# A change to a kernel

A Trainium2 kernel in raw Bass. Each change is traced through the code before it is run; then its result is given, and at the end why.

## The inputs

From the reference program:

~~~python
kernel_name = 'mk_xattn_seq_d4_seqx_r8_403a2b'
~~~

The reference program's inputs, by name, type and shape:

~~~text
x: float32 [4, 256, 256]
ctx_1024: float32 [4, 256, 128]
pos_1xS: int32 [1, 256]
mask_BxS2_bk0: bool [4, 256]
mask_BxS_ik0: int32 [4, 256]
L0_xattn_ln_q_g: float32 [256]
L0_xattn_ln_q_b: float32 [256]
L0_xattn_Wq: float32 [256, 1024]
L0_xattn_Wkv: float32 [128, 2048]
L0_xattn_Wo: float32 [1024, 256]
L0_xattn_attn_gate: float32 [1]
L0_xattn_ln_ff_g: float32 [256]
L0_xattn_ln_ff_b: float32 [256]
L0_xattn_W1: float32 [256, 1024]
L0_xattn_W2: float32 [1024, 256]
L0_xattn_ff_gate: float32 [1]
L1_xattn_ln_in_w: float32 [256]
L1_xattn_ln_post_attn_w: float32 [256]
L1_xattn_ln_post_cross_w: float32 [256]
L1_xattn_v_qkv: float32 [256, 768]
L1_xattn_l_qkv: float32 [256, 768]
L1_xattn_v_dense: float32 [256, 256]
L1_xattn_l_dense: float32 [256, 256]
L1_xattn_cq_w: float32 [256, 128]
L1_xattn_ckv_w: float32 [128, 256]
L1_xattn_cdense_w: float32 [128, 256]
L1_xattn_v_gate: float32 [256, 688]
L1_xattn_v_up: float32 [256, 688]
L1_xattn_v_down: float32 [688, 256]
L1_xattn_l_gate: float32 [256, 688]
L1_xattn_l_up: float32 [256, 688]
L1_xattn_l_down: float32 [688, 256]
L2_xattn_W_mem: float32 [256, 128]
L2_xattn_W_gate: float32 [256, 512]
L2_xattn_b_gate: float32 [256]
L2_xattn_norm_w: float32 [256]
L3_xattn_ln_q_g: float32 [256]
L3_xattn_ln_q_b: float32 [256]
L3_xattn_Wq: float32 [256, 1024]
L3_xattn_Wkv: float32 [128, 2048]
L3_xattn_Wo: float32 [1024, 256]
L3_xattn_attn_gate: float32 [1]
L3_xattn_ln_ff_g: float32 [256]
L3_xattn_ln_ff_b: float32 [256]
L3_xattn_W1: float32 [256, 1024]
L3_xattn_W2: float32 [1024, 256]
L3_xattn_ff_gate: float32 [1]
~~~

## The kernel

This version passes the check below. Parts that the changes do not touch are left out, as marked.

~~~python
from contextlib import ExitStack
import numpy as np
import concourse.bass as bass
from concourse import mybir
F32 = mybir.dt.float32
F32R = mybir.dt.float32r
I32 = mybir.dt.int32
U8 = mybir.dt.uint8
ALU = mybir.AluOpType
ACT = mybir.ActivationFunctionType
AX_X = mybir.AxisListType.X
P = 128
B, T, D = 4, 256, 256
TT, KD = T // P, D // P
DC = 128
SLOTS = 2
ITERS = B // SLOTS
H = 16
XD, INNER = 64, 1024
KI = INNER // P
FF = 1024
SD = D // H
CD = DC // H
MLP = 688
MT = -(-MLP // P)
# ... lines 26 to 30 left out
PROBS, PTS, SMALL, MASKED = 4, 8, 8, 2
LAG_T, LAG_O = 3, 5
PHASES = {0: "x", 1: "self", 2: "cross", 3: "mem", 4: "x"}
def schedule():
    order = []
    def each(kind, phase, n=1):
# ... lines 37 to 46 stand in the diff
                order.append(("probs", phase, *items[i - 1]))
            if 0 <= i - LAG_T < len(items):
                order.append(("probsT", phase, *items[i - LAG_T]))
# ... lines 50 to 112 stand in the diff
def head_of(phase, i):
    kind = PHASES[phase]
# ... lines 115 to 118 left out
    return i
def values_bank(phase, s, b):
# ... lines 121 to 130 stand in the diff
        key = (kind, phase, s, i)
        if kind == "values":
# ... lines 133 to 139 stand in the diff
        if kind != "values":
            filled_before[unit[key][0]] += 1
            fills[key] = filled_before[unit[key][0]]
    nth, seen = {}, {}
    for step in order:
        seen[step[0]] = seen.get(step[0], 0) + 1
        nth[step] = seen[step[0]]
    with ExitStack() as ctx:
        top = [-(-nc.sbuf_base // 64) * 64]
        def place(name, shape, dtype=F32, at=None):
            size = int(np.prod(shape[1:])) * (1 if dtype == U8 else 4)
            offset = top[0] if at is None else at
            if at is None:
                top[0] += -(-size // 64) * 64
                assert top[0] <= nc.sbuf_usable_end, (name, top[0])
            tensor = nc.alloc_sbuf_tensor_at(name, list(shape), dtype, offset=offset)
            return tensor.ap() if hasattr(tensor, "ap") else tensor
# ... lines 157 to 161 left out
        KB = 1024
# ... lines 163 to 166 left out
        w_1 = place("w_1", [P, KD, FF], at=w_ff)
        w_2 = place("w_2", [P, KI, D], at=w_ff + KD * FF * 4)
# ... lines 169 to 173 left out
        w_ckv = place("w_ckv", [P, 2 * DC])
        w_cdense = place("w_cdense", [P, D])
        w_gate = place("w_gate", [P, 2 * KD, D])
        w_memT = place("w_memT", [P, D])
        ident = place("ident", [P, P])
        causal = place("causal", [P, 2 * P])
        iota = place("iota", [P, TT])
        gains = place("gains", [P, 22])
        rot = place("rot", [P, TT, 2, 2, SD])
# ... lines 183 to 190 stand in the diff
        x, h, hT, ctxT, kmem, vmem = [], [], [], [], [], []
        qT, kT, v, g_act, qs, ks, qc, kc, vs, vc, sg, acts, slot_at = ([] for _ in range(13))
        for s in range(SLOTS):
# ... lines 194 to 204 left out
            g_act.append(place(f"g_act{s}", [P, KI, T], at=big))
# ... lines 206 to 212 stand in the diff
            acts.append(place(f"acts{s}", [P, 2, MT, T], at=big + 6 * KB))
        ctx_in_sb = [h[s] for s in range(SLOTS)]
        masked = place("masked", [P, MASKED, TT, T])
        probs_at = region(PROBS * TT * T * 4)
        probs = place("probs", [P, PROBS, TT, T], at=probs_at)
        probsT_at = region(PTS * 2 * T * 4)
        probsT = place("probsT", [P, PTS, 2 * T], at=probsT_at)
# ... lines 220 to 226 left out
        q_tmp = place("q_tmp", [P, 2, H, 4, SD], at=probsT_at)
# ... lines 228 to 244 stand in the diff
        mz = [place(f"mz{s}", [P, TT, D], at=qT_at[s] + 2 * KB) for s in range(SLOTS)]
        mg = [place(f"mg{s}", [P, TT, D], at=qT_at[s] + 4 * KB) for s in range(SLOTS)]
        bank = [ctx.enter_context(nc.psum_tensor(f"bank{i}", [P, 512], F32)) for i in range(8)]
        def sem(name):
            return ctx.enter_context(nc.semaphore(name))
# ... lines 250 to 255 left out
        h_ready = sem("h_ready")
        var_ready = sem("var_ready")
        rstd_ready = sem("rstd_ready")
        stack_ready = sem("stack_ready")
# ... lines 260 to 293 stand in the diff
        def wait_filled(eng, key):
            eng.wait_ge(filled[unit[key][0]], fills[key])
# ... lines 296 to 298 left out
        def wait_free(pe, key):
# ... lines 300 to 306 stand in the diff
            return nth[("scores", phase, s, hd)] - 1
        def by_no():
            return {head_no(p_, s_, i_): (p_, s_, i_) for k_, p_, s_, i_ in order if k_ == "scores"}
# ... lines 310 to 315 stand in the diff
            def load_attention(layer, done):
                sp.dma_start(w_kv[:, :], xw[layer]["Wkv"]).then_inc(done, 16)
                sp.dma_start(w_q[:, :, :], xw[layer]["Wq"].rearrange("(k p) n -> p k n", p=P)).then_inc(done, 16)
                sp.dma_start(w_o[:, :, :], xw[layer]["Wo"].rearrange("(k p) n -> p k n", p=P)).then_inc(done, 16)
            def load_ff(layer, done):
                sp.dma_start(w_1[:, :, :], xw[layer]["W1"].rearrange("(k p) n -> p k n", p=P)).then_inc(done, 16)
                sp.dma_start(w_2[:, :, :], xw[layer]["W2"].rearrange("(k p) n -> p k n", p=P)).then_inc(done, 16)
            def load_mlp(done):
                for n, w in enumerate(("v_gate", "l_gate", "v_up", "l_up")):
                    sp.dma_start(w_gu[:, n, :, :], l1[w].rearrange("(k p) n -> p k n", p=P)).then_inc(done, 16)
                for n, w in enumerate(("v_down", "l_down")):
                    full = (MT - 1) * P
# ... lines 328 to 358 stand in the diff
                load_mlp(mlp_loaded)
                wait_filled(sp, ("down", 5, SLOTS - 1, 0))
                load_ff(3, ff3_loaded)
# ... lines 362 to 397 stand in the diff
                    before = n - RINGS["scores"][1]
# ... lines 399 to 514 left out
            with pe.Fori(0, ITERS) as it:
                for step in order:
# ... lines 517 to 521 left out
                    elif kind == "values":
# ... lines 523 to 529 stand in the diff
                            wait_drained(pe, ("down", 5, s, 0))
                            src = x[s]
# ... lines 532 to 559 left out
                    elif kind == "ff1":
# ... lines 561 to 570 stand in the diff
                        for u in range(4):
                            wait_drained(pe, ("ff1", phase, s, u))
# ... lines 573 to 584 left out
                    elif kind == "stackT":
                        if phase == 1:
# ... lines 587 to 592 left out
                            else:
                                tiles = [k_tmp[:, buf, 8 * (u - 2) + 2 * j:8 * (u - 2) + 2 * j + 2, :, :, :] for j in range(4)]
                        else:
                            t, which = i % TT, i // TT
# ... lines 597 to 605 stand in the diff
                            wait_drained(pe, ("O", 1, s, g))
# ... lines 607 to 612 stand in the diff
                        products(step, [(tok(t), [(hT[s][:, 0, k, tok(t)], w_cq[:, k, :]) for k in range(KD)])
# ... lines 614 to 625 left out
                    elif kind == "down":
                        pe.wait_ge(acts_ready, nth[("gateup", 5, s, MT - 1)])
                        rows = [slice(0, P if m < MT - 1 else MLAST) for m in range(MT)]
                        products(step, [(wide(t), [(acts[s][rows[m], e, m, tok(t)], w_down[rows[m], e, m, :])
# ... lines 630 to 635 stand in the diff
                    elif kind == "mgate":
                        wait_drained(pe, ("mctxT", 3, s, 0))
# ... lines 638 to 642 left out
        def _(act):
            def copy(dst, src, scale=1.0):
                return nc.scalar.activation(dst, src, ACT.Copy, scale=scale)
            def by_k(w):
                return w.rearrange("(k p) n -> p k n", p=P)
# ... lines 648 to 668 stand in the diff
                    if kind == "ctxT":
# ... lines 670 to 675 stand in the diff
                        copy(kT[s][:, 2 * i:2 * i + 2, :], src[:, :].rearrange("p (k t) -> p k t", k=2)).then_inc(free, 1)
                    elif kind == "qproj":
                        copy(qT[s][:, 2 * i:2 * i + 2, :], src[:, :].rearrange("p (k t) -> p k t", k=2),
                             -float(XD) ** -0.5).then_inc(free, 1)
                    elif kind == "ff1":
                        nc.scalar.activation(g_act[s][:, 2 * i:2 * i + 2, :], src[:, :].rearrange("p (k t) -> p k t", k=2),
# ... lines 682 to 688 stand in the diff
                        copy(pairs[:, :, 3 * SD:4 * SD], halves[:, :, 1, :]).then_inc(free, 1)
# ... lines 690 to 722 left out
                    elif kind == "probsT":
                        n, cols = head_no(phase, s, i), 3 * P if PHASES[phase] == "self" else 2 * T
                        if n >= PTS:
                            p_, s_, i_ = head_at[n - PTS]
                            act.wait_ge(values_done, nth[("values", p_, s_, i_ // min(4, heads_of(p_)))])
                        wait_filled(act, step)
# ... lines 729 to 735 stand in the diff
        def _(pool):
            nc.gpsimd.memset(half[:, :], -0.5).then_inc(setup_pool, 1)
            pool.wait_ge(setup_pool, 1)
            with pool.Fori(0, ITERS) as it:
                for step in order:
                    kind, phase, s, i = step
                    if kind in ("norm", "fuse"):
                        pool.wait_ge(var_ready, root_no[step])
# ... lines 744 to 751 stand in the diff
        def _(dve):
            steps = [0]
            def then(ins):
                steps[0] += 1
                ins.then_inc(dve_step, 1)
                dve.wait_ge(dve_step, steps[0])
# ... lines 758 to 768 left out
            setup_then(ts(pos_n[:, :], pos_f[:, :], 0.0, float(T - 1), ALU.max, ALU.min))
# ... lines 770 to 781 stand in the diff
                for t in range(TT):
# ... lines 783 to 791 left out
            def statistics(s, src):
                for t in range(TT):
                    last = nc.vector.bn_stats(stats[:, s, t, :], src[:, t, :])
# ... lines 795 to 801 stand in the diff
                tt(expert[:, :, 0, 0:T - 1], eq[:, :, 0:T - 1], eq[:, :, 1:T], ALU.mult)
                then(nc.vector.memset(expert[:, :, 0, T - 1:T], 0.0))
                then(ts(expert[:, :, 1, :], expert[:, :, 0, :], -1.0, 1.0, ALU.mult, ALU.add))
                for step in order:
                    kind, phase, s, i = step
                    what = PHASES.get(phase)
# ... lines 808 to 817 stand in the diff
                        rms = phase in (1, 2, 5)
                        statistics(s, x[s])
                        root(s, step, rms)
                        for t in range(TT):
                            if rms:
                                last = ts(h[s][:, t, :], x[s][:, t, :], rstd[:, s, t:t + 1], None, ALU.mult)
                            else:
# ... lines 825 to 848 stand in the diff
                        if n >= SMALL:
# ... lines 850 to 909 left out
                    elif kind == "rotary":
# ... lines 911 to 935 left out
                        tt(k_tmp[:, buf, :, :, 1, :], k2, k_tmp[:, buf, :, :, 0, :], ALU.subtract).then_inc(stack_ready, 1)
# ... lines 937 to 955 stand in the diff
                                vals = both[:, t, 1, :, :].rearrange("p (a c) d -> p a c d", c=4)
                                last = copy(heads[:, :, c, CD * c:CD * c + CD], vals[:, :, c, :])
                        last.then_inc(drained[unit[ckv][0]], 1)
# ... lines 959 to 973 stand in the diff
                        ins = tt(sg[s][rows, i, :], src[rows, T:2 * T], sg[s][rows, i, :], ALU.mult)
                        ins.then_inc(free, 1)
# ... lines 976 to 978 left out
                        last.then_inc(acts_ready, 1)
# ... lines 980 to 1004 stand in the diff
    causal[:, P:] = np.triu(np.full((P, P), NEG, f), 1)
# ... lines 1006 to 1009 left out
    rot = np.concatenate([rows * f(-float(SD) ** -0.5), rows], -1).astype(f)
    iota = np.arange(T, dtype=f).reshape(TT, P).T.copy()
    return {"ident": np.eye(P, dtype=f), "causal": causal, "iota": iota, "rot": rot}
def kernel(**inputs):
# ... lines 1014 to 1017 left out
    def feed(name, a):
        a = np.ascontiguousarray(a)
        arrays[name] = a
        return nc.dram_tensor(name, a.shape, mybir.dt.from_np(a.dtype), kind="ExternalInput").ap()
    x = feed("x", inputs["x"])
    ctx = feed("ctx", inputs["ctx_1024"])
    pos = feed("pos", inputs["pos_1xS"])
    media = feed("media_mask", inputs["mask_BxS2_bk0"])
# ... lines 1026 to 1034 stand in the diff
~~~

## The check

Each version is built for the chip and then run in the instruction-level simulator with its race detector on. The run must end, and the outputs must be finite and agree with the reference within bounds. A version can fail by a data race, a semaphore race, a deadlock, NaN or inf, wrong values, a read of memory that it has not written, or a refusal by the build. The simulator fills memory that was never written with NaN and refuses most reads of bytes that still belong to an earlier tile.

## Change 1, to the kernel above

~~~diff
--- before.py
+++ after.py
@@ -37,10 +37,12 @@
         for s in range(SLOTS):
             for i in range(n):
                 order.append((kind, phase, s, i))
-    def attention(phase, heads):
+    def attention(phase, heads, filler=()):
         items = [(s, h) for s in range(SLOTS) for h in range(heads)]
         batch = min(4, heads)
         for i in range(len(items) + LAG_O + batch):
+            if i == len(items):
+                order.extend(filler)
             if i < len(items):
                 order.append(("scores", phase, *items[i]))
             if 0 <= i - 1 < len(items):
@@ -50,63 +52,81 @@
             o = i - LAG_O
             if 0 <= o < len(items) and o % batch == batch - 1:
                 order.append(("values", phase, items[o][0], items[o][1] // batch))
+    def step(kind, phase, s, i=0):
+        order.append((kind, phase, s, i))
+    def run(kind, phase, s, n, first=0):
+        order.extend((kind, phase, s, i) for i in range(first, n))
+    def onward(last, last_phase, phase, filler=()):
+        step(last, last_phase, 0)
+        step("norm", phase, 0)
+        step(last, last_phase, 1)
+        order.extend(filler)
+        step("hT", phase, 0)
+        step("norm", phase, 1)
+    def feed_forward(phase):
+        run("ff1", phase, 0, 2)
+        step("hT", phase, 1)
+        run("ff1", phase, 0, 4, 2)
+        run("ff1", phase, 1, 4)
     each("ctxT", 0)
-    for phase in (0, 4):
-        if phase == 4:
-            each("norm", 1)
-            each("hT", 1)
-            tiles = [(s, t) for s in range(SLOTS) for t in range(TT)]
-            for n in range(len(tiles) + 1):
-                if n < len(tiles):
-                    order.append(("qk", 1, *tiles[n]))
-                    order.append(("v", 1, *tiles[n]))
-                    order.append(("rotary", 1, *tiles[n]))
-                if n:
-                    s, t = tiles[n - 1]
-                    order.extend(("stackT", 1, s, 4 * t + u) for u in range(4))
-            attention(1, H)
-            for s in range(SLOTS):
-                order.append(("out", 1, s, 0))
-                order.append(("norm", 2, s, 0))
-            for s in range(SLOTS):
-                order.append(("ckv", 2, s, 0))
-            for s in range(SLOTS):
-                order.append(("ksplit", 2, s, 0))
-                order.extend(("stackT", 2, s, t) for t in range(TT))
-            each("hT", 2)
-            each("cq", 2)
-            for s in range(SLOTS):
-                order.append(("qsplit", 2, s, 0))
-                order.extend(("stackT", 2, s, TT + t) for t in range(TT))
-            attention(2, H)
-            for s in range(SLOTS):
-                order.append(("out", 2, s, 0))
-                order.append(("norm", 5, s, 0))
-            each("mem", 3, 2)
-            for s in range(SLOTS):
-                order.append(("hT", 5, s, 0))
-                order.extend(("gateup", 5, s, i) for i in range(MT))
-            each("down", 5)
-            each("hT", 3)
-            attention(3, 1)
-            each("mctxT", 3)
-            each("mgate", 3)
-            each("fuse", 3)
-        each("norm", phase)
-        for s in range(SLOTS):
-            order.extend(("kproj", phase, s, i) for i in range(4))
-            order.extend(("vproj", phase, s, i) for i in range(4))
-        for s in range(SLOTS):
-            order.append(("hT", phase, s, 0))
-            order.extend(("qproj", phase, s, i) for i in range(4))
-        attention(phase, H)
-        for s in range(SLOTS):
-            order.append(("out", phase, s, 0))
-            order.append(("norm", phase + 6, s, 0))
-        for s in range(SLOTS):
-            order.append(("hT", phase + 6, s, 0))
-            order.extend(("ff1", phase + 6, s, i) for i in range(4))
-        each("ff2", phase + 6)
+    each("norm", 0)
+    for s in range(SLOTS):
+        run("kproj", 0, s, 4)
+        run("vproj", 0, s, 4)
+    for s in range(SLOTS):
+        step("hT", 0, s)
+        run("qproj", 0, s, 4)
+    attention(0, H)
+    onward("out", 0, 6, [("ckv", 2, s, 0) for s in range(SLOTS)])
+    each("ksplit", 2)
+    feed_forward(6)
+    for s in range(SLOTS):
+        run("stackT", 2, s, TT)
+    onward("ff2", 6, 1)
+    tiles = [(s, t) for s in range(SLOTS) for t in range(TT)]
+    for n in range(len(tiles) + 1):
+        if n == 1:
+            step("hT", 1, 1)
+        if n < len(tiles):
+            for kind in ("qk", "v", "rotary"):
+                step(kind, 1, *tiles[n])
+        if n:
+            s, t = tiles[n - 1]
+            run("stackT", 1, s, 4 * t + 4, 4 * t)
+    attention(1, H)
+    onward("out", 1, 2)
+    step("cq", 2, 0)
+    step("qsplit", 2, 0)
+    step("hT", 2, 1)
+    step("cq", 2, 1)
+    step("qsplit", 2, 1)
+    for s in range(SLOTS):
+        run("stackT", 2, s, 2 * TT, TT)
+    attention(2, H)
+    onward("out", 2, 5, [("mem", 3, s, i) for s in range(SLOTS) for i in range(2)])
+    run("gateup", 5, 0, 2)
+    step("hT", 5, 1)
+    run("gateup", 5, 0, MT, 2)
+    run("gateup", 5, 1, MT)
+    each("down", 5)
+    each("hT", 3)
+    attention(3, 1, [("kproj", 4, 0, i) for i in range(4)])
+    each("mctxT", 3)
+    run("vproj", 4, 0, 4)
+    each("mgate", 3)
+    step("fuse", 3, 0)
+    step("norm", 4, 0)
+    run("kproj", 4, 1, 4)
+    step("fuse", 3, 1)
+    step("norm", 4, 1)
+    run("vproj", 4, 1, 4)
+    for s in range(SLOTS):
+        step("hT", 4, s)
+        run("qproj", 4, s, 4)
+    attention(4, H)
+    onward("out", 4, 10)
+    feed_forward(10)
+    each("ff2", 10)
     return order
 RING_OF = {"scores": "scores", "probsT": "probsT"}
 NO_BANK = {"norm", "rotary", "ksplit", "qsplit", "probs", "fuse"}
@@ -121,10 +141,11 @@
     per = {"x": 1, "self": 2, "cross": 4, "mem": 1}[PHASES[phase]]
     return ("O", phase, s, b // per), b % per == 0, b % per == per - 1
 def fused_layers(
-    nc, x_in, ctx_in, pos_in, media_mask_in, expert_mask_in, xw, l1, l2, consts, out,
+    nc, x_in, ctx_in, pos_in, media_mask_in, expert_mask_in, gains_in, gates_in, fusion_rows_in, xw, l1, l2, consts, out,
 ):
     order = schedule()
     unit, used, fills, filled_before = {}, {r: 0 for r in RINGS}, {}, [0] * 8
+    others = 0
     for kind, phase, s, i in order:
         if kind in NO_BANK:
             continue
@@ -133,7 +154,10 @@
             key, opens, _ = values_bank(phase, s, i)
             if not opens:
                 continue
-        ring = RING_OF.get(kind, "main")
+        ring = RING_OF.get(kind)
+        if ring is None:
+            ring = "main" if kind == "values" or others % 5 in (0, 2, 4) else "probsT"
+            others += kind != "values"
         first, banks = RINGS[ring]
         unit[key] = (first + used[ring] % banks, used[ring] // banks)
         used[ring] += 1
@@ -183,8 +207,7 @@
         half = place("half", [P, TT])
         gates = place("gates", [P, 4])
         gates_raw = place("gates_raw", [P, 4])
-        b_gate = place("b_gate", [P, D])
-        norm_w = place("norm_w", [P, D])
+        fusion_rows = place("fusion_rows", [P, 2, D])
         expert = place("expert", [P, SLOTS, 2, T])
         media = place("media", [P, SLOTS, T])
         media_raw = place("media_raw", [P, SLOTS, T], U8)
@@ -206,7 +229,7 @@
             qs.append(place(f"qs{s}", [P, 8, T], F32R, at=big))
             ks.append(place(f"ks{s}", [P, 8, T], F32R, at=big + 8 * KB))
             qc.append(place(f"qc{s}", [P, 4, T], F32R, at=big))
-            kc.append(place(f"kc{s}", [P, 4, T], F32R, at=big + 8 * KB))
+            kc.append(place(f"kc{s}", [P, 4, T], F32R))
             vs.append(place(f"vs{s}", [P, TT, H, 32], at=big + 16 * KB))
             vc.append(place(f"vc{s}", [P, TT, H, 32], at=big + 20 * KB))
             sg.append(place(f"sg{s}", [P, MT, T], at=big))
@@ -228,17 +251,14 @@
         k_tmp = place("k_tmp", [P, 2, H, 2, 2, SD], at=probsT_at + 8 * KB)
         rot_a = place("rot_a", [P, 2, H, SD], at=probs_at)
         rot_b = place("rot_b", [P, 2, H, SD], at=probs_at + 2 * KB)
-        qc_tmp = place("qc_tmp", [P, TT * H, 4, CD], at=probsT_at)
-        kc_tmp = place("kc_tmp", [P, TT * H, 2, 2, CD], at=probsT_at + 4 * KB)
-        qc_raw = place("qc_raw", [P, TT * H, CD], at=probsT_at + 8 * KB)
+        qc_tmp = place("qc_tmp", [P, SLOTS, TT * H, 4, CD], at=probsT_at)
+        kc_tmp = place("kc_tmp", [P, SLOTS, TT * H, 2, 2, CD], at=probsT_at + 8 * KB)
+        qc_raw = place("qc_raw", [P, SLOTS, TT * H, CD], at=probs_at + 4 * KB)
         pos_raw = place("pos_raw", [P, T], I32, at=probsT_at)
         pos_f = place("pos_f", [P, T], at=probsT_at + KB)
         pos_n = place("pos_n", [P, T], at=probsT_at + 2 * KB)
         onehot = place("onehot", [P, TT, T], at=probsT_at + 3 * KB)
         rot_tab = place("rot_tab", [P, TT, 64], at=probsT_at + 5 * KB)
-        wmem_raw = place("wmem_raw", [P, KD, DC], at=probsT_at + 6 * KB)
-        gain_rows = place("gain_rows", [22, P], at=probsT_at + 7 * KB)
-        wgate_raw = place("wgate_raw", [P, KD, 2 * D], at=probsT_at + 8 * KB)
         expert_raw = place("expert_raw", [P, SLOTS, T], I32)
         qT_at = [slot_at[s] for s in range(SLOTS)]
         mctx = [place(f"mctx{s}", [P, TT, D], at=qT_at[s]) for s in range(SLOTS)]
@@ -260,34 +280,37 @@
         split_ready = sem("split_ready")
         silu_ready = sem("silu_ready")
         acts_ready = sem("acts_ready")
-        mgate_exp = sem("mgate_exp")
-        v_zeroed = sem("v_zeroed")
+        mgate_ready = sem("mgate_ready")
+        vs_zeroed = sem("vs_zeroed")
+        vc_zeroed = sem("vc_zeroed")
         dve_step = sem("dve_step")
-        x_loaded = sem("x_loaded")
-        ctx_loaded = sem("ctx_loaded")
-        masks_loaded = sem("masks_loaded")
+        ff0_loaded = sem("ff0_loaded")
         attn3_loaded = sem("attn3_loaded")
         mlp_loaded = sem("mlp_loaded")
         ff3_loaded = sem("ff3_loaded")
-        out_stored = sem("out_stored")
         engines_done = sem("engines_done")
         per_iteration = [s.num for s in (
             *filled, *drained, negmax_ready, exp_ready, probs_ready, values_done, h_ready, var_ready,
-            rstd_ready, stack_ready, split_ready, silu_ready, acts_ready, mgate_exp, v_zeroed, dve_step,
-            x_loaded, ctx_loaded, masks_loaded, attn3_loaded, mlp_loaded,
-            ff3_loaded, out_stored, engines_done)]
+            rstd_ready, stack_ready, split_ready, silu_ready, acts_ready, mgate_ready, vs_zeroed, vc_zeroed, dve_step,
+            ff0_loaded, attn3_loaded, mlp_loaded, ff3_loaded, engines_done)]
         assert per_iteration == list(range(per_iteration[0], per_iteration[0] + len(per_iteration)))
         iteration_open = sem("iteration_open")
+        ident_loaded = sem("ident_loaded")
+        ctx_loaded = sem("ctx_loaded")
+        x_loaded = sem("x_loaded")
+        masks_loaded = sem("masks_loaded")
         attn0_loaded = sem("attn0_loaded")
-        ff0_loaded = sem("ff0_loaded")
+        out_stored = sem("out_stored")
+        ckv_loaded = sem("ckv_loaded")
         l1_loaded = sem("l1_loaded")
         params_loaded = sem("params_loaded")
+        late_loaded = sem("late_loaded")
         setup_pe = sem("setup_pe")
         setup_dve = sem("setup_dve")
         setup_act = sem("setup_act")
         setup_pool = sem("setup_pool")
         setup_step = sem("setup_step")
-        ATTN_DMAS, FF_DMAS, MLP_DMAS, L1_DMAS, PARAM_DMAS = 3, 2, 4 + 2 * 2, 7, 7 + 11 + 4 + 2
+        ATTN_DMAS, FF_DMAS, MLP_DMAS, L1_DMAS, PARAM_DMAS, LATE_DMAS = 3, 2, 4 + 2 * 2, 6, 5, 4
         GAIN = {0: 0, 6: 4, 4: 8, 10: 12, 1: 16, 5: 18, 2: 20}
         def bank_of(key):
             return bank[unit[key][0]]
@@ -300,7 +323,7 @@
             b, n = unit[key]
             if n:
                 pe.wait_ge(drained[b], n)
-        unit_kinds_act = {"ctxT", "kproj", "qproj", "ff1", "v", "stackT", "mem", "gateup", "mctxT"}
+        unit_kinds_act = {"ctxT", "kproj", "vproj", "qproj", "ff1", "v", "stackT", "mem", "gateup", "mctxT"}
         def heads_of(phase):
             return 1 if PHASES[phase] == "mem" else H
         def head_no(phase, s, hd):
@@ -310,6 +333,7 @@
         head_at = by_no()
         split_no = {step: n + 1 for n, step in enumerate(st for st in order if st[0] in ("ksplit", "qsplit"))}
         root_no = {step: n + 1 for n, step in enumerate(st for st in order if st[0] in ("norm", "fuse"))}
+        SETUP_BANK = 0
         block = ctx.enter_context(nc.Block())
         @block.sync
         def _(sp):
@@ -328,31 +352,30 @@
                     sp.dma_start(w_down[:, n, 0:MT - 1, :],
                                  l1[w][0:full, :].rearrange("(k p) n -> p k n", p=P)).then_inc(done, 16)
                     sp.dma_start(w_down[0:MLAST, n, MT - 1, :], l1[w][full:MLP, :]).then_inc(done, 16)
-            sp.dma_start(ident[:, :], consts["ident"]).then_inc(params_loaded, 16)
-            sp.dma_start(causal[:, :], consts["causal"]).then_inc(params_loaded, 16)
+            def load_ctx(first):
+                for s in range(SLOTS):
+                    sp.dma_start(ctx_in_sb[s][:, :, 0:DC],
+                                 ctx_in[first + s].rearrange("(t p) d -> p t d", p=P)).then_inc(ctx_loaded, 16)
+            def load_x(first):
+                for s in range(SLOTS):
+                    sp.dma_start(x[s][:, :, :], x_in[first + s].rearrange("(t p) d -> p t d", p=P)).then_inc(x_loaded, 16)
+                for s in range(SLOTS):
+                    sp.dma_start(media_raw[:, s, :], media_mask_in[first + s].partition_broadcast(P)).then_inc(masks_loaded, 16)
+                    sp.dma_start(expert_raw[:, s, :], expert_mask_in[first + s].partition_broadcast(P)).then_inc(masks_loaded, 16)
+            sp.dma_start(ident[:, :], consts["ident"]).then_inc(ident_loaded, 16)
+            load_ctx(0)
+            sp.dma_start(pos_raw[:, :], pos_in.partition_broadcast(P).rearrange("p a t -> p (a t)")).then_inc(params_loaded, 16)
             sp.dma_start(iota[:, :], consts["iota"]).then_inc(params_loaded, 16)
             sp.dma_start(rot_tab[:, :, :], consts["rot"].rearrange("(k p) n -> p k n", p=P)).then_inc(params_loaded, 16)
-            sp.dma_start(pos_raw[:, :], pos_in.partition_broadcast(P).rearrange("p a t -> p (a t)")).then_inc(params_loaded, 16)
-            sp.dma_start(wmem_raw[:, :, :], l2["W_mem"].rearrange("(k p) n -> p k n", p=P)).then_inc(params_loaded, 16)
-            sp.dma_start(wgate_raw[:, :, :], l2["W_gate"].rearrange("(k p) n -> p k n", p=P)).then_inc(params_loaded, 16)
-            for n, g in enumerate((xw[0]["ln_q_g"], xw[0]["ln_q_b"], xw[0]["ln_ff_g"], xw[0]["ln_ff_b"],
-                                   xw[3]["ln_q_g"], xw[3]["ln_q_b"], xw[3]["ln_ff_g"], xw[3]["ln_ff_b"],
-                                   l1["ln_in_w"], l1["ln_post_attn_w"], l1["ln_post_cross_w"])):
-                sp.dma_start(gain_rows[2 * n:2 * n + 2, :], g.rearrange("(k p) -> k p", p=P)).then_inc(params_loaded, 16)
-            for n, g in enumerate((xw[0]["attn_gate"], xw[0]["ff_gate"], xw[3]["attn_gate"], xw[3]["ff_gate"])):
-                sp.dma_start(gates_raw[:, n:n + 1], g.partition_broadcast(P)).then_inc(params_loaded, 16)
-            sp.dma_start(b_gate[:, :], l2["b_gate"].partition_broadcast(P)).then_inc(params_loaded, 16)
-            sp.dma_start(norm_w[:, :], l2["norm_w"].partition_broadcast(P)).then_inc(params_loaded, 16)
+            sp.dma_start(gains[:, :], gains_in).then_inc(params_loaded, 16)
+            sp.dma_start(gates_raw[:, :], gates_in.partition_broadcast(P)).then_inc(params_loaded, 16)
+            load_x(0)
+            sp.dma_start(causal[:, :], consts["causal"]).then_inc(late_loaded, 16)
+            sp.dma_start(w_memT[:, :], l2["W_mem"]).then_inc(late_loaded, 16)
+            sp.dma_start(w_gate[:, :, :], l2["W_gate"].rearrange("(k p) n -> p k n", p=P)).then_inc(late_loaded, 16)
+            sp.dma_start(fusion_rows[:, :, :], fusion_rows_in.partition_broadcast(P)).then_inc(late_loaded, 16)
             with sp.Fori(0, ITERS) as it:
-                for s in range(SLOTS):
-                    sp.dma_start(ctx_in_sb[s][:, :, 0:DC],
-                                 ctx_in[it * SLOTS + s].rearrange("(t p) d -> p t d", p=P)).then_inc(ctx_loaded, 16)
-                for s in range(SLOTS):
-                    sp.dma_start(x[s][:, :, :],
-                                 x_in[it * SLOTS + s].rearrange("(t p) d -> p t d", p=P)).then_inc(x_loaded, 16)
-                for s in range(SLOTS):
-                    sp.dma_start(media_raw[:, s, :], media_mask_in[it * SLOTS + s].partition_broadcast(P)).then_inc(masks_loaded, 16)
-                    sp.dma_start(expert_raw[:, s, :], expert_mask_in[it * SLOTS + s].partition_broadcast(P)).then_inc(masks_loaded, 16)
+                load_ff(0, ff0_loaded)
                 wait_filled(sp, ("out", 0, SLOTS - 1, 0))
                 load_attention(3, attn3_loaded)
                 wait_filled(sp, ("ff2", 6, SLOTS - 1, 0))
@@ -362,36 +385,30 @@
                 wait_filled(sp, ("out", 4, SLOTS - 1, 0))
                 load_attention(0, attn0_loaded)
                 wait_filled(sp, ("ff2", 10, SLOTS - 1, 0))
-                load_ff(0, ff0_loaded)
+                load_ctx(it * -SLOTS + (ITERS - 1) * SLOTS)
                 for s in range(SLOTS):
                     wait_drained(sp, ("ff2", 10, s, 0))
                     sp.dma_start(out[it * SLOTS + s].rearrange("(t p) d -> p t d", p=P), x[s][:, :, :]).then_inc(out_stored, 16)
-                sp.wait_ge(out_stored, 16 * SLOTS)
                 sp.wait_ge(engines_done, 4)
                 sp.sem_clear(range(per_iteration[0], per_iteration[-1] + 1))
                 sp.sem_inc(iteration_open, 1)
+                sp.wait_ge(out_stored, it * (16 * SLOTS) + 16 * SLOTS)
+                load_x(it * -SLOTS + (ITERS - 1) * SLOTS)
             sp.wait_ge(attn0_loaded, 16 * ATTN_DMAS * (ITERS + 1))
-            sp.wait_ge(ff0_loaded, 16 * FF_DMAS * (ITERS + 1))
+            sp.wait_ge(ctx_loaded, 16 * SLOTS * (ITERS + 1))
+            sp.wait_ge(x_loaded, 16 * SLOTS * (ITERS + 1))
+            sp.wait_ge(masks_loaded, 32 * SLOTS * (ITERS + 1))
         @block.tensor
         def _(pe):
             mm, tr = nc.tensor.matmul, nc.tensor.transpose
-            pe.wait_ge(params_loaded, 16 * PARAM_DMAS)
-            tr(bank[5][:, 0:22], gain_rows[:, :], ident[0:22, 0:22])
-            for k in range(KD):
-                tr(bank[5][:, 128 + 128 * k:256 + 128 * k], wmem_raw[:, k, :], ident[:, :])
-            for f in range(2 * KD):
-                for k in range(KD):
-                    last = tr(bank[3 + f // 2][:, D * (f % 2) + P * k:D * (f % 2) + P * k + P],
-                              wgate_raw[:, k, P * f:P * f + P], ident[:, :])
-            last.then_inc(setup_pe, 1)
             pe.wait_ge(setup_dve, 1)
             for t in range(TT):
                 for k in range(TT):
-                    last = mm(bank[6][:, 64 * t:64 * t + 64], onehot[:, k, t * P:(t + 1) * P], rot_tab[:, k, :],
+                    last = mm(bank[SETUP_BANK][:, 64 * t:64 * t + 64], onehot[:, k, t * P:(t + 1) * P], rot_tab[:, k, :],
                               start=(k == 0), stop=(k == TT - 1))
             last.then_inc(setup_pe, 1)
+            pe.wait_ge(ident_loaded, 16)
             pe.wait_ge(setup_dve, 2)
-            pe.wait_ge(setup_act, 1)
             def scores(phase, s, hd):
                 key, n = ("scores", phase, s, hd), head_no(phase, s, hd)
                 if n >= RINGS["scores"][1]:
@@ -523,7 +540,7 @@
                         values(phase, s, i)
                     elif kind == "ctxT":
                         if s == 0:
-                            pe.wait_ge(ctx_loaded, 16 * SLOTS)
+                            pe.wait_ge(ctx_loaded, it * (16 * SLOTS) + 16 * SLOTS)
                         turn(step, [ctx_in_sb[s][:, t, 0:DC] for t in range(TT)])
                     elif kind == "hT":
                         if phase == 3:
@@ -561,10 +578,7 @@
                         if i == 0:
                             wait_drained(pe, ("hT", phase, s, 0))
                             if s == 0:
-                                if phase == 6:
-                                    pe.wait_ge(ff0_loaded, it * (16 * FF_DMAS) + 16 * FF_DMAS)
-                                else:
-                                    pe.wait_ge(ff3_loaded, 16 * FF_DMAS)
+                                pe.wait_ge(ff0_loaded if phase == 6 else ff3_loaded, 16 * FF_DMAS)
                         products(step, [(wide(n), [(w_1[:, k, tok(2 * i + n)], hT[s][:, 0, k, :]) for k in range(KD)])
                                         for n in range(2)])
                     elif kind == "ff2":
@@ -597,9 +611,9 @@
                             if t == 0:
                                 pe.wait_ge(split_ready, split_no[("ksplit", "qsplit")[which], 2, s, 0])
                             if which == 0:
-                                tiles = [kc_tmp[:, H * t + 4 * j:H * t + 4 * j + 4, :, :, :] for j in range(4)]
+                                tiles = [kc_tmp[:, s, H * t + 4 * j:H * t + 4 * j + 4, :, :, :] for j in range(4)]
                             else:
-                                tiles = [qc_tmp[:, H * t + 4 * j:H * t + 4 * j + 4, :, :] for j in range(4)]
+                                tiles = [qc_tmp[:, s, H * t + 4 * j:H * t + 4 * j + 4, :, :] for j in range(4)]
                         turn(step, tiles)
                     elif kind == "out" and phase == 1:
                         for g in range(2):
@@ -607,6 +621,8 @@
                         products(step, [(wide(t), [(hT[s][:, e, g, tok(t)], w_dense[:, e, g, :])
                                                    for e in range(2) for g in range(2)]) for t in range(TT)])
                     elif kind == "ckv":
+                        if s == 0:
+                            pe.wait_ge(ckv_loaded, 16)
                         products(step, [(wide(t), [(ctxT[s][:, tok(t)], w_ckv[:, :])]) for t in range(TT)])
                     elif kind == "cq":
                         wait_drained(pe, ("hT", 2, s, 0))
@@ -630,6 +646,8 @@
                                                    for m in range(MT) for e in range(2)]) for t in range(TT)])
                     elif kind == "mem":
                         if i == 0:
+                            if s == 0:
+                                pe.wait_ge(late_loaded, 16 * LATE_DMAS)
                             products(step, [(wide(k), [(w_memT[:, tok(k)], ctxT[s][:, :])]) for k in range(KD)])
                         else:
                             products(step, [(wide(t), [(ctxT[s][:, tok(t)], w_memT[:, :])]) for t in range(TT)])
@@ -648,21 +666,19 @@
             act.dma_start(w_kv[:, :], xw[0]["Wkv"]).then_inc(attn0_loaded, 16)
             act.dma_start(w_q[:, :, :], by_k(xw[0]["Wq"])).then_inc(attn0_loaded, 16)
             act.dma_start(w_o[:, :, :], by_k(xw[0]["Wo"])).then_inc(attn0_loaded, 16)
-            act.dma_start(w_1[:, :, :], by_k(xw[0]["W1"])).then_inc(ff0_loaded, 16)
-            act.dma_start(w_2[:, :, :], by_k(xw[0]["W2"])).then_inc(ff0_loaded, 16)
+            act.dma_start(w_ckv[:, :], l1["ckv_w"]).then_inc(ckv_loaded, 16)
             for e, w in enumerate(("v_qkv", "l_qkv")):
                 act.dma_start(w_qkv[:, e, :, :], by_k(l1[w])).then_inc(l1_loaded, 16)
             for e, w in enumerate(("v_dense", "l_dense")):
                 act.dma_start(w_dense[:, e, :, :], by_k(l1[w])).then_inc(l1_loaded, 16)
             act.dma_start(w_cq[:, :, :], by_k(l1["cq_w"])).then_inc(l1_loaded, 16)
-            act.dma_start(w_ckv[:, :], l1["ckv_w"]).then_inc(l1_loaded, 16)
             act.dma_start(w_cdense[:, :], l1["cdense_w"]).then_inc(l1_loaded, 16)
             act.wait_ge(params_loaded, 16 * PARAM_DMAS)
             nc.scalar.activation(gates[:, :], gates_raw[:, :], ACT.Tanh).then_inc(setup_act, 1)
             with act.Fori(0, ITERS) as it:
                 for step in order:
                     kind, phase, s, i = step
-                    if kind in unit_kinds_act or (kind == "hT" and phase == 3):
+                    if kind in unit_kinds_act or (kind == "hT" and phase not in (1, 5)):
                         wait_filled(act, step)
                         src = bank_of(step)
                         free = drained[unit[step][0]]
@@ -670,6 +686,16 @@
                         copy(ctxT[s][:, :], src[:, 0:T]).then_inc(free, 1)
                     elif kind == "hT" and phase == 3:
                         copy(hT[s][:, 0, :, :], src[:, :].rearrange("p (k t) -> p k t", k=KD)).then_inc(free, 1)
+                    elif kind == "hT" and phase not in (1, 5):
+                        for k in range(KD):
+                            c, cols = GAIN[phase] + k, slice(k * T, (k + 1) * T)
+                            bias = 0.0 if phase == 2 else gains[:, c + KD:c + KD + 1]
+                            last = nc.scalar.activation(hT[s][:, 0, k, :], src[:, cols], ACT.Identity,
+                                                        bias=bias, scale=gains[:, c:c + 1])
+                        last.then_inc(free, 1)
+                    elif kind == "vproj":
+                        t, c = i // 2, i % 2
+                        copy(v[s][:, t, 512 * c:512 * c + 512], src[:, :]).then_inc(free, 1)
                     elif kind == "mctxT":
                         copy(hT[s][:, 1, :, :], src[:, :].rearrange("p (k t) -> p k t", k=KD)).then_inc(free, 1)
                     elif kind == "kproj":
@@ -682,7 +708,7 @@
                                              ACT.Gelu).then_inc(free, 1)
                     elif kind == "v":
                         if i == 0:
-                            act.wait_ge(v_zeroed, 2 * s + 1)
+                            act.wait_ge(vs_zeroed, s + 1)
                         pairs = vs[s][:, i, :, :].rearrange("p (j c) d -> p j (c d)", c=2)
                         halves = src[:, 0:D].rearrange("p (j c d) -> p j c d", c=2, d=SD)
                         copy(pairs[:, :, 0:SD], halves[:, :, 0, :])
@@ -729,7 +755,7 @@
                         copy(probsT[:, n % PTS, 0:cols], bank_of(step)[:, 0:cols]).then_inc(drained[unit[step][0]], 1)
                     elif kind == "mgate":
                         wait_drained(act, step)
-                        nc.scalar.activation(mg[s][:, :, :], mz[s][:, :, :], ACT.Exp, scale=-1.0).then_inc(mgate_exp, 1)
+                        nc.scalar.activation(mg[s][:, :, :], mz[s][:, :, :], ACT.Sigmoid).then_inc(mgate_ready, 1)
                 act.drain().then_inc(engines_done, 1)
                 act.wait_ge(iteration_open, it + 1)
         @block.gpsimd
@@ -744,8 +770,8 @@
                         nc.gpsimd.tensor_tensor(rstd[:, s, :], ms[:, s, :], half[:, :], ALU.pow).then_inc(rstd_ready, 1)
                     elif kind == "values" and phase == 0 and i == 3:
                         pool.wait_ge(values_done, nth[step])
-                        nc.gpsimd.memset(vs[s][:, :, :, :], 0.0).then_inc(v_zeroed, 1)
-                        nc.gpsimd.memset(vc[s][:, :, :, :], 0.0).then_inc(v_zeroed, 1)
+                        nc.gpsimd.memset(vc[s][:, :, :, :], 0.0).then_inc(vc_zeroed, 1)
+                        nc.gpsimd.memset(vs[s][:, :, :, :], 0.0).then_inc(vs_zeroed, 1)
                 pool.drain().then_inc(engines_done, 1)
                 pool.wait_ge(iteration_open, it + 1)
         @block.vector
@@ -770,12 +796,8 @@
             for k in range(TT):
                 last = ts(onehot[:, k, :], pos_n[:, :], iota[:, k:k + 1], None, ALU.is_equal)
             last.then_inc(setup_dve, 1)
-            dve.wait_ge(setup_pe, 2)
-            for f in range(2):
-                copy(w_gate[:, 2 * f:2 * f + 2, :], bank[3 + f][:, :].rearrange("p (k d) -> p k d", k=2))
-            copy(gains[:, :], bank[5][:, 0:22])
-            copy(w_memT[:, :], bank[5][:, 128:384])
-            copy(rot[:, :, :, :, :].rearrange("p t a b d -> p (t a b d)"), bank[6][:, 0:128]).then_inc(setup_dve, 1)
+            dve.wait_ge(setup_pe, 1)
+            copy(rot[:, :, :, :, :].rearrange("p t a b d -> p (t a b d)"), bank[SETUP_BANK][:, 0:128]).then_inc(setup_dve, 1)
             dve.wait_ge(setup_dve, 2)
             dve.wait_ge(setup_act, 1)
             def root(s, step, mean_square):
@@ -795,7 +817,7 @@
                 then(last)
             BEFORE_NORM = {1: ("ff2", 6), 2: ("out", 1), 5: ("out", 2), 6: ("out", 0), 10: ("out", 4)}
             with dve.Fori(0, ITERS) as it:
-                dve.wait_ge(masks_loaded, 16 * 2 * SLOTS)
+                dve.wait_ge(masks_loaded, it * (32 * SLOTS) + 32 * SLOTS)
                 ts(media[:, :, :], media_raw[:, :, :], 0.0, NEG, ALU.is_equal, ALU.mult)
                 eq = masked[:, 0, :, :]
                 then(ts(eq, expert_raw[:, :, :], 1.0, None, ALU.is_equal))
@@ -808,10 +830,12 @@
                     if kind in ("out", "vproj", "hT", "qk", "ff2", "gateup", "down", "ckv", "cq", "mgate") and phase != 3 or kind == "mgate":
                         src = bank_of(step)
                         free = drained[unit[step][0]]
+                    if kind == "qk" and s == 0 and i == 0:
+                        dve.wait_ge(late_loaded, 16 * LATE_DMAS)
                     if kind == "norm":
                         if phase == 0:
                             if s == 0:
-                                dve.wait_ge(x_loaded, 16 * SLOTS)
+                                dve.wait_ge(x_loaded, it * (16 * SLOTS) + 16 * SLOTS)
                             wait_drained(dve, ("ctxT", 0, s, 0))
                         elif phase in BEFORE_NORM:
                             wait_drained(dve, (*BEFORE_NORM[phase], s, 0))
@@ -825,24 +849,14 @@
                                 last = ts(h[s][:, t, :], x[s][:, t, :], mv[:, s, t, 0:1], rstd[:, s, t:t + 1],
                                           ALU.subtract, ALU.mult)
                         last.then_inc(h_ready, 1)
-                    elif kind == "hT" and phase != 3:
+                    elif kind == "hT" and phase in (1, 5):
                         wait_filled(dve, step)
                         for k in range(KD):
                             c, cols = GAIN[phase] + k, slice(k * T, (k + 1) * T)
-                            if phase in (1, 5):
-                                for e in range(2):
-                                    last = stt(out=hT[s][:, e, k, :], in0=src[:, cols], scalar=gains[:, c:c + 1],
-                                               in1=expert[:, s, e, :], op0=ALU.mult, op1=ALU.mult)
-                            elif phase == 2:
-                                last = ts(hT[s][:, 0, k, :], src[:, cols], gains[:, c:c + 1], None, ALU.mult)
-                            else:
-                                last = ts(hT[s][:, 0, k, :], src[:, cols], gains[:, c:c + 1],
-                                          gains[:, c + KD:c + KD + 1], ALU.mult, ALU.add)
+                            for e in range(2):
+                                last = stt(out=hT[s][:, e, k, :], in0=src[:, cols], scalar=gains[:, c:c + 1],
+                                           in1=expert[:, s, e, :], op0=ALU.mult, op1=ALU.mult)
                         last.then_inc(free, 1)
-                    elif kind == "vproj":
-                        wait_filled(dve, step)
-                        t, c = i // 2, i % 2
-                        copy(v[s][:, t, 512 * c:512 * c + 512], src[:, :]).then_inc(free, 1)
                     elif kind == "scores":
                         n = head_no(phase, s, i)
                         wait_filled(dve, step)
@@ -937,19 +951,17 @@
                     elif kind == "ksplit":
                         ckv = ("ckv", 2, s, 0)
                         wait_filled(dve, ckv)
-                        if s:
-                            wait_filled(dve, ("stackT", 2, s - 1, TT - 1))
                         both = bank_of(ckv)[:, :].rearrange("p (t w h d) -> p t w h d", t=TT, w=2, h=H)
                         for t in range(TT):
                             k2 = both[:, t, 0, :, :].unsqueeze(2).to_broadcast([P, H, 2, CD])
-                            last = copy(kc_tmp[:, H * t:H * t + H, :, 0, :].bitcast(F32R), k2)
+                            last = copy(kc_tmp[:, s, H * t:H * t + H, :, 0, :].bitcast(F32R), k2)
                         then(last)
                         for t in range(TT):
                             k2 = both[:, t, 0, :, :].unsqueeze(2).to_broadcast([P, H, 2, CD])
-                            last = tt(kc_tmp[:, H * t:H * t + H, :, 1, :], k2,
-                                      kc_tmp[:, H * t:H * t + H, :, 0, :], ALU.subtract)
+                            last = tt(kc_tmp[:, s, H * t:H * t + H, :, 1, :], k2,
+                                      kc_tmp[:, s, H * t:H * t + H, :, 0, :], ALU.subtract)
                         last.then_inc(split_ready, 1)
-                        dve.wait_ge(v_zeroed, 2 * s + 2)
+                        dve.wait_ge(vc_zeroed, s + 1)
                         for c in range(4):
                             for t in range(TT):
                                 heads = vc[s][:, t, :, :].rearrange("p (a c) d -> p a c d", c=4)
@@ -959,15 +971,13 @@
                     elif kind == "qsplit":
                         cq = ("cq", 2, s, 0)
                         wait_filled(dve, cq)
-                        if s:
-                            wait_filled(dve, ("stackT", 2, s - 1, 2 * TT - 1))
                         flat = bank_of(cq)[:, 0:TT * DC].rearrange("p (h d) -> p h d", d=CD)
-                        ins = ts(qc_raw, flat, float(CD) ** -0.5, None, ALU.mult)
+                        ins = ts(qc_raw[:, s, :, :], flat, float(CD) ** -0.5, None, ALU.mult)
                         ins.then_inc(drained[unit[cq][0]], 1)
                         wait_drained(dve, cq)
-                        q2 = qc_raw[:, :, :].unsqueeze(2).to_broadcast([P, TT * H, 2, CD])
-                        then(copy(qc_tmp[:, :, 0:2, :].bitcast(F32R), q2))
-                        tt(qc_tmp[:, :, 2:4, :], q2, qc_tmp[:, :, 0:2, :], ALU.subtract).then_inc(split_ready, 1)
+                        q2 = qc_raw[:, s, :, :].unsqueeze(2).to_broadcast([P, TT * H, 2, CD])
+                        then(copy(qc_tmp[:, s, :, 0:2, :].bitcast(F32R), q2))
+                        tt(qc_tmp[:, s, :, 2:4, :], q2, qc_tmp[:, s, :, 0:2, :], ALU.subtract).then_inc(split_ready, 1)
                     elif kind == "gateup":
                         rows = slice(0, P if i < MT - 1 else MLAST)
                         dve.wait_ge(silu_ready, nth[step])
@@ -980,25 +990,25 @@
                     elif kind == "mgate":
                         wait_filled(dve, step)
                         tt(mz[s][:, :, :], src[:, :].rearrange("p (t d) -> p t d", t=TT),
-                           b_gate[:, :].unsqueeze(1).to_broadcast([P, TT, D]), ALU.add).then_inc(free, 1)
+                           fusion_rows[:, 0:1, :].to_broadcast([P, TT, D]), ALU.add).then_inc(free, 1)
                     elif kind == "fuse":
-                        dve.wait_ge(mgate_exp, s + 1)
-                        then(ts(mg[s], mg[s], 1.0, None, ALU.add))
-                        then(nc.vector.reciprocal(mg[s], mg[s]))
+                        dve.wait_ge(mgate_ready, s + 1)
                         then(tt(mg[s], mg[s], mctx[s], ALU.mult))
                         then(tt(x[s], x[s], mg[s], ALU.add))
                         statistics(s, x[s])
                         root(s, step, True)
                         for t in range(TT):
                             last = stt(out=x[s][:, t, :], in0=x[s][:, t, :], scalar=rstd[:, s, t:t + 1],
-                                       in1=norm_w[:, :], op0=ALU.mult, op1=ALU.mult)
+                                       in1=fusion_rows[:, 1, :], op0=ALU.mult, op1=ALU.mult)
                         then(last)
                 dve.drain().then_inc(engines_done, 1)
                 dve.wait_ge(iteration_open, it + 1)
-_X = ["ln_q_g", "ln_q_b", "Wq", "Wkv", "Wo", "attn_gate", "ln_ff_g", "ln_ff_b", "W1", "W2", "ff_gate"]
-_L1 = ["ln_in_w", "ln_post_attn_w", "ln_post_cross_w", "v_qkv", "l_qkv", "v_dense", "l_dense", "cq_w", "ckv_w",
-       "cdense_w", "v_gate", "v_up", "v_down", "l_gate", "l_up", "l_down"]
-_L2 = ["W_mem", "W_gate", "b_gate", "norm_w"]
+_X = ["Wq", "Wkv", "Wo", "W1", "W2"]
+_L1 = ["v_qkv", "l_qkv", "v_dense", "l_dense", "cq_w", "ckv_w", "cdense_w", "v_gate", "v_up", "v_down", "l_gate",
+       "l_up", "l_down"]
+_GAINS = [f"L{n}_xattn_{g}" for n in (0, 3) for g in ("ln_q_g", "ln_q_b", "ln_ff_g", "ln_ff_b")]
+_GAINS += [f"L1_xattn_{g}" for g in ("ln_in_w", "ln_post_attn_w", "ln_post_cross_w")]
+_GATES = [f"L{n}_xattn_{g}" for n in (0, 3) for g in ("attn_gate", "ff_gate")]
 def _constants():
     f = np.float32
     causal = np.zeros((P, 2 * P), f)
@@ -1026,9 +1036,13 @@
     expert = feed("expert_mask", inputs["mask_BxS_ik0"])
     xw = {n: {k: feed(f"L{n}_{k}", inputs[f"L{n}_xattn_{k}"]) for k in _X} for n in (0, 3)}
     l1 = {k: feed(f"L1_{k}", inputs[f"L1_xattn_{k}"]) for k in _L1}
-    l2 = {k: feed(f"L2_{k}", inputs[f"L2_xattn_{k}"]) for k in _L2}
+    l2 = {k: feed(f"L2_{k}", np.asarray(inputs[f"L2_xattn_{k}"]).T) for k in ("W_mem", "W_gate")}
+    columns = [np.asarray(inputs[k]).reshape(KD, P).T for k in _GAINS]
+    gains = feed("gains", np.concatenate(columns, axis=1))
+    gates = feed("gates", np.concatenate([np.asarray(inputs[k]) for k in _GATES]))
+    fusion_rows = feed("fusion_rows", np.stack([np.asarray(inputs["L2_xattn_b_gate"]), np.asarray(inputs["L2_xattn_norm_w"])]))
     consts = {k: feed(f"const_{k}", a) for k, a in _constants().items()}
     out = nc.dram_tensor("out", (B, T, D), F32, kind="ExternalOutput").ap()
-    fused_layers(nc, x, ctx, pos, media, expert, xw, l1, l2, consts, out)
+    fused_layers(nc, x, ctx, pos, media, expert, gains, gates, fusion_rows, xw, l1, l2, consts, out)
     r = _run(nc, [arrays], core_ids=[0])
     return r.results[0]["out"]
~~~

### Trace

1. Hunks in diff order.
- `schedule()`: rewritten order with `onward`, `feed_forward` and a `filler`.
- Signature, and ring choice: `others % 5` spreads units over "main" and "probsT".
- `fusion_rows` replaces `b_gate` and `norm_w`. `kc` leaves `big + 8 * KB`. `qc_tmp`, `kc_tmp`, `qc_raw` gain a slot dimension; staging buffers go.
- Semaphores: `mgate_ready`, `vs_zeroed`, `vc_zeroed`, `ident_loaded`, `ckv_loaded`, `late_loaded`; several become cumulative, `ff0_loaded` per-iteration.
- SP: parameter loads, and prefetch of ctx and x.
- PE: shorter setup in bank 0; new waits.
- ACT: takes `vproj`, `hT` except 1, 3-special and 5, and Sigmoid.
- Pool: split memset signals. DVE: matching removals.
- Host: transposed `W_mem`, `W_gate`, packed gains, gates, rows.

2. DMA counts. Parameters: pos_raw, iota, rot_tab, gains, gates_raw are 5, as `PARAM_DMAS`. Late: causal, w_memT, w_gate, fusion_rows are 4. L1: two qkv, two dense, cq, cdense are 6; ckv has its own semaphore and `pe.wait_ge(ckv_loaded, 16)`. The counts agree.

3. First readers of the loaded data. `gains` is read by ACT after `act.wait_ge(params_loaded, ...)` and by DVE after `setup_act`, which ACT raises after that wait. `ident`: PE waits `ident_loaded`. `causal` and `fusion_rows`: DVE waits `late_loaded` 64 at the first `qk`, before scores of phase 1 and before `mgate`. `w_memT` and `w_gate`: PE waits 64 at the first `mem`, before `mgate`. Each has a writer and a wait.

4. Host layouts. The old setup put W_gate[128k+j, 128f+p] at w_gate[p, f, 128k+j]; the new load of W_gate.T with `"(k p) n -> p k n"` gives the same element. `w_memT` is [128, 256] from W_mem.T, equal to the two old transposes. Gains come as 11 vectors of 2 columns, in the order of `GAIN`: L0 at 0..7, L3 at 8..15, L1 at 16, 18, 20. Values match.

5. Prefetch. `it * -SLOTS + (ITERS - 1) * SLOTS` gives 2 at it=0 and 0 at it=1, so the last trip reloads rows 0 and 1 harmlessly. `ctx_loaded`: 32 before the loop, PE waits 32, then 64; the final wait is 96. `x_loaded` is likewise 32, 64, 96; `masks_loaded` 64, 128, 192. None is in the cleared range, and later loads are issued only after earlier ones were consumed, so a partial count cannot meet a wait.

6. Does `load_ctx` overwrite live h? SP first waits `("ff2", 10, 1, 0)` filled. PE transposed h for `hT` 10 before that, and PSUM writes land in issue order by the Trainium skill's PSUM page. DVE wrote h in `norm` 10 before those transposes. The ff2 drain body is left out; the printed lines show only x as its result. In the next trip `norm` 0 waits for `ctxT` drained before rewriting h.

7. Does `load_x` race with the store or with the opened iteration? SP waits `out_stored` at 32 then 64, cumulative, then loads. DVE reads masks and x only after their cumulative waits. The old raw masks were read before `engines_done`. Closed. `load_ff(0, ff0_loaded)` at a trip's start follows the preceding `engines_done`; PE waits 32 before ff1 6, and the clear follows PE's own signal.

8. `kc_tmp` covers probsT_at+8K to 16K (2·32·4·8·4 = 8192 bytes). Can `ksplit`, now just after phase 0, overwrite probsT still being read? DVE waits ckv filled; PE issued ckv after all values 0 and out 0. Then `k_tmp` occupies the same 8K: `rotary` works from `qk`, which PE issues after the stackT 2 reads. The rotary body is left out, though it must consume the filled qk. `qc_tmp` is 0..8K, and `qsplit` waits cq after attention 1. `qc_raw` is 2 KiB at probs_at+4K, inside 8 KiB, clear of rot_a and rot_b at 0..4K.

9. Early kc and vc. ks in phase 1 occupies `big + 8 * KB`, which would have destroyed an early kc; kc now has its own space, 2 x 4 KiB. vc is 20..24K, vs 16..20K, g_act 0..8K, qs 0..8K, so vc survives phases 6 and 1. `vc_zeroed` rises to s+1 after `values_done` of that slot. Pool issues both memsets before the norms of phase 6, so DVE waiting on Pool makes no cycle. The whole SBUF sum cannot be formed from the printed lines.

10. Trip through `onward("out", 0, 6, ckv)`. PE: out s0, out s1, ckv s0, ckv s1, hT s0, ff1 0,1, hT s1. DVE: drain out s0, norm s0, drain out s1, norm s1, ksplit s0, s1. No DVE step needs a later PE step. ACT drains hT s0, then ff1. A bank held by ckv is released by `ksplit`, which waits only for ckv and Pool. `split_no` is 1, 2 for ksplit and 3, 4 for qsplit, the DVE order.

11. Ring mixing: `wait_free` asks `drained[b] >= n` with one fill per turn, whichever engine drained it. Fills are numbered in PE order. An O unit of phase 2 spans four values steps, but no other non-attention unit is issued between them; phase 3 has one values step per O. No turn can be skipped.

12. Phase 4 early. At i=2 of `attention(3, 1, ...)` four kproj of slot 0 are issued; ACT overwrites kT[0]. Could acts, 6..18K, still be read? `down` precedes on PE, and filled kproj implies it is complete. Is mctx, mz or mg (0..6K of the qT space) touched by kproj or vproj? Their placement is left out; qT alone is shown sharing that start. qproj comes after fuse: hT 4 needs `h_ready` from norm 4, after fuse on DVE.

13. ACT's new work. `activation(..., ACT.Identity, bias=..., scale=gains[:, c:c+1])` is scale·in+bias with [P,1] operands, legal per the Trainium skill's ScalarE page, reading PSUM into SBUF. vproj copies drain in ACT order, so a wait on the last covers the earlier ones. Sigmoid writes mg directly, equal to 1/(1+exp(-z)); fuse drops the add and reciprocal accordingly, and `mgate_ready` reaches s+1.

14. Setup bank 0: PE writes after `setup_dve` 1, DVE copies after `setup_pe` 1, PE proceeds after `setup_dve` 2. Closed.

15. Weighing: no fault is established. The riskiest new access is `load_ctx` into h, closed by `wait_filled(sp, ("ff2", 10, SLOTS - 1, 0))`; next is kc_tmp over probsT, closed by `wait_filled(dve, ckv)`. The hidden placements, and the builder's handling of a negative loop coefficient, remain as residual doubt. The forecast is a pass.

Verdict before the run: it passes the check (chance of passing: 77 in 100).

### Result

The version passed the check.

## Why change 1 passed

A near version failed with a data race:

~~~text
RaceCondition: Single-core race (core 0)
READ(w_ckv_59) without proper synchronization with prior op WRITE(w_ckv_59) that updates l1_loaded to 96, but this READ only waited on l1_loaded >= 0. The prior op is SDMA packets on HWDGE queue of Activation (qActDynamicHW) engines 0,1,2,3,4,5,6,7,8,9,10,11,12,13,14,15 (#8 on engine 0).
Prior Instruction I-2883 : ACT DMACopy out=[dt.float32@w_ckv_59_set:[[256, 128], [1, 256]]] in=[dt.float32@L1_ckv_w_set:[[256, 128], [1, 256]]] queue=qActDynamicHW mode=Copy oob_is_err=True cce_op=AluOpType.bypass single_packet=False ant_dge_precooked=True  update:S[l1_loaded]+=16
[cut]
~~~

From that version to this one:

~~~diff
--- before.py
+++ after.py
@@ -302,4 +302,5 @@
         attn0_loaded = sem("attn0_loaded")
         out_stored = sem("out_stored")
+        ckv_loaded = sem("ckv_loaded")
         l1_loaded = sem("l1_loaded")
         params_loaded = sem("params_loaded")
@@ -310,5 +311,5 @@
         setup_pool = sem("setup_pool")
         setup_step = sem("setup_step")
-        ATTN_DMAS, FF_DMAS, MLP_DMAS, L1_DMAS, PARAM_DMAS, LATE_DMAS = 3, 2, 4 + 2 * 2, 7, 5, 4
+        ATTN_DMAS, FF_DMAS, MLP_DMAS, L1_DMAS, PARAM_DMAS, LATE_DMAS = 3, 2, 4 + 2 * 2, 6, 5, 4
         GAIN = {0: 0, 6: 4, 4: 8, 10: 12, 1: 16, 5: 18, 2: 20}
         def bank_of(key):
@@ -621,4 +622,6 @@
                                                    for e in range(2) for g in range(2)]) for t in range(TT)])
                     elif kind == "ckv":
+                        if s == 0:
+                            pe.wait_ge(ckv_loaded, 16)
                         products(step, [(wide(t), [(ctxT[s][:, tok(t)], w_ckv[:, :])]) for t in range(TT)])
                     elif kind == "cq":
@@ -664,4 +667,5 @@
             act.dma_start(w_q[:, :, :], by_k(xw[0]["Wq"])).then_inc(attn0_loaded, 16)
             act.dma_start(w_o[:, :, :], by_k(xw[0]["Wo"])).then_inc(attn0_loaded, 16)
+            act.dma_start(w_ckv[:, :], l1["ckv_w"]).then_inc(ckv_loaded, 16)
             for e, w in enumerate(("v_qkv", "l_qkv")):
                 act.dma_start(w_qkv[:, e, :, :], by_k(l1[w])).then_inc(l1_loaded, 16)
@@ -669,5 +673,4 @@
                 act.dma_start(w_dense[:, e, :, :], by_k(l1[w])).then_inc(l1_loaded, 16)
             act.dma_start(w_cq[:, :, :], by_k(l1["cq_w"])).then_inc(l1_loaded, 16)
-            act.dma_start(w_ckv[:, :], l1["ckv_w"]).then_inc(l1_loaded, 16)
             act.dma_start(w_cdense[:, :], l1["cdense_w"]).then_inc(l1_loaded, 16)
             act.wait_ge(params_loaded, 16 * PARAM_DMAS)
~~~

The weak point is the early `ckv`. The passing kernel reached `("ckv", 2, s, 0)` after all of self-attention; the change issues it as filler in `onward("out", 0, 6, ...)`, before the first `qk`. `w_ckv` is loaded once by an ACT-queue DMA, so PE needs a wait on it before this first matmul.

The near version kept that load as the sixth of seven increments on `l1_loaded`, 6 x 16 = 96, the value in the message. PE's read there had waited only on `l1_loaded >= 0`, that is, on nothing. In the old order a later wait on `l1_loaded` likely came first; that line is not printed.

This version loads `w_ckv` under `ckv_loaded`, ahead of the qkv weights, and PE runs `pe.wait_ge(ckv_loaded, 16)` at `s == 0`, covering slot 1 as well. `L1_DMAS` falls from 7 to 6 to match. `ckv_loaded` is created after `iteration_open`, outside `per_iteration`, so `sem_clear` leaves it at 16 and the second trip passes; the weights are not rewritten.

The rule is in the message and in the Trainium skill's DMA page: a reader is ordered behind a DMA by waiting for its full completion count.

The trace in hindsight. The forecast was right. Step 2 came nearest: it recorded that "ckv has its own semaphore" with PE's wait of 16, but treated it as a count. Step 3 listed first readers without `w_ckv`, and step 10 placed `ckv` early without asking which load it needs, so the near version's hole was covered, not examined.

Steps 6, 8, 9, 12 and 15 rest partly on left-out lines: the ff2 drain, the rotary body, the SBUF sum, and the kT and v placements (mctx, mz and mg are printed, at 0, 2 and 4 KiB from `qT_at[s]`). The pass settles for this build and simulator that the space fits, the negative loop coefficient builds, and no race was detected there. It settles nothing about the chip.

To carry over. When a schedule change moves a step earlier, check for every weight it reads that the same engine has already waited for that weight's DMA, or for a signal that another engine raises after that wait; a wait that formerly ran first may now come later.
